# A change to a kernel

A Trainium2 kernel in raw Bass. Each change is traced through the code before it is run; then its result is given, and at the end why.

## The inputs

The reference program's inputs, by name, type and shape:

~~~text
L0_attn_hidden_states: float32 [2, 1024, 256]
L0_attn_Wq: float32 [2048, 256]
L0_attn_Wk: float32 [2048, 256]
L0_attn_Wv: float32 [2048, 256]
L0_attn_conv_q: float32 [2048, 4]
L0_attn_conv_k: float32 [2048, 4]
L0_attn_conv_v: float32 [2048, 4]
L0_attn_A_log: float32 [16]
L0_attn_dt_bias: float32 [2048]
L0_attn_Wsv: float32 [128, 128]
L0_attn_Wb1: float32 [32, 3]
L0_attn_bb1: float32 [32]
L0_attn_Wb2: float32 [1, 32]
L0_attn_bb2: float32 [1]
L0_attn_Wa1: float32 [32, 3]
L0_attn_ba1: float32 [32]
L0_attn_Wa2: float32 [1, 32]
L0_attn_ba2: float32 [1]
L0_attn_Wg1: float32 [128, 256]
L0_attn_Wg2: float32 [2048, 128]
L0_attn_bg2: float32 [2048]
L0_attn_norm_w: float32 [128]
L0_attn_Wo: float32 [256, 2048]
L0_ffn_w1: float32 [704, 256]
L0_ffn_w2: float32 [704, 256]
L0_ffn_w3: float32 [256, 704]
L1_attn_Wq: float32 [2048, 256]
L1_attn_Wk: float32 [512, 256]
L1_attn_Wv: float32 [512, 256]
L1_attn_Wo: float32 [256, 2048]
L1_attn_bo: float32 [256]
L1_ffn_w_gate_up: float32 [2048, 256]
L1_ffn_w_down: float32 [256, 1024]
L2_attn_wq: float32 [256, 256]
L2_attn_bq: float32 [256]
L2_attn_wk: float32 [256, 32]
L2_attn_bk: float32 [32]
L2_attn_wv: float32 [256, 32]
L2_attn_bv: float32 [32]
L2_attn_wo: float32 [256, 256]
L2_attn_bo: float32 [256]
L2_ffn_gate_weight: float32 [16, 256]
L2_ffn_fc_up_blocks_scale: float32 [16, 16, 128]
L2_ffn_fc_up_global_scale: float32 [1]
L2_ffn_fc_down_blocks_scale: float32 [16, 8, 256]
L2_ffn_fc_down_global_scale: float32 [1]
L2_ffn_fc_up_qweights: int32 [16, 256, 128]
L2_ffn_fc_down_qweights: int32 [16, 128, 256]
L3_attn_qkv_w: float32 [6144, 256]
L3_attn_out_w: float32 [256, 2048]
L3_attn_gate_w: float32 [2048, 256]
L3_attn_norm_w: float32 [2048]
L3_ffn_router_w: float32 [8, 256]
L3_ffn_w_gate: float32 [8, 256, 176]
L3_ffn_w_up: float32 [8, 256, 176]
L3_ffn_w_down: float32 [8, 176, 256]
L3_ffn_sw_gate: float32 [256, 704]
L3_ffn_sw_up: float32 [256, 704]
L3_ffn_sw_down: float32 [704, 256]
L3_ffn_shared_gate_w: float32 [256]
~~~

## The kernel

This version passes the check below. Parts that the changes do not touch are left out, as marked.

~~~python
from contextlib import ExitStack
import numpy as np
import concourse.bass as bass
from concourse import mybir
ALU = mybir.AluOpType
ACT = mybir.ActivationFunctionType
F32 = mybir.dt.float32
I32 = mybir.dt.int32
AX = mybir.AxisListType.X
ds = bass.ds
P = 128
B, S, D = 2, 1024, 256
NT = B * S // P
KD = D // P
GRP = 512
# ... lines 16 to 18 left out
class Chain:
    def __init__(self, eng, sem, base):
        self.eng, self.sem, self.base, self.n, self.at = eng, sem, base, 0, {}
    def did(self, instruction, *step):
        instruction.then_inc(self.sem, 1)
        self.n += 1
        self.at[step] = self.n
        return self.n
    def after(self, *step):
        self.need(self.at[step])
    def need(self, step):
        self.eng.wait_ge(self.sem, self.base + step)
    def link(self, instruction):
        self.need(self.did(instruction))
def bc(ap, axis, n):
    v = ap.unsqueeze(axis)
    shape = list(v.shape)
    shape[axis] = n
    return v.to_broadcast(shape)
# ... lines 38 to 47 left out
def load_and_norm(nc, T, ins):
    with ExitStack() as c:
        sb = lambda n, s: c.enter_context(nc.sbuf_tensor("n0" + n, s, F32))
# ... lines 51 to 60 left out
        with nc.Block() as block:
# ... lines 62 to 68 left out
            def _(dve):
# ... lines 70 to 75 left out
                def normalise(g):
                    dve.wait_ge(squared, C * (g + 1))
                    nc.vector.tensor_scalar(var[:, g], var[:, g], 1.0 / D, 1e-5, ALU.mult, ALU.add).then_inc(var_ready, 1)
                    dve.wait_ge(rstd_ready, g + 1)
                    nc.vector.tensor_tensor(group(xn, g), group(xn, g), bc(rstd[:, g], 2, D), ALU.mult).then_inc(xn_ready, 1)
# ... lines 81 to 126 left out
BW = 1 << BL
# ... lines 128 to 137 left out
def delta_attention(nc, T, ins):
    with ExitStack() as c:
        sb = lambda n, s: c.enter_context(nc.sbuf_tensor("d_" + n, s, F32))
# ... lines 141 to 148 left out
        half = sb("half", [P, 1])
# ... lines 150 to 167 left out
        tot = sb("tot", [P, 2, 2 * GRP])
# ... lines 169 to 183 left out
        act_steps, pool_steps, dve_steps = sem("act_steps"), sem("pool_steps"), sem("dve_steps")
# ... lines 185 to 216 left out
        band = lambda r: slice(r * BW, (r + 1) * BW)
# ... lines 218 to 221 left out
        tok = lambda u: ((u % 2) * 2 + (u // 2) % 2) * GRP
# ... lines 223 to 233 left out
        with nc.Block() as block:
# ... lines 235 to 251 left out
            def _(pe):
# ... lines 253 to 257 left out
                def products(u, lv):
                    h = 1 << lv
                    if lv < BL:
                        out = lpd[:, 0:P].rearrange("p (x c m h) -> p x c m h", x=2, c=NC, h=h)
                        moving = kq[:, u % 2].rearrange("p x (c r m two h) -> p x c r m two h", c=NC, r=NB, two=2, h=h)
                        for k in range(NC):
                            for r in range(NB):
                                last = nc.tensor.matmul(out[band(r), :, k], kF[:, u % 2, blk(k, r)], moving[:, :, k, r, :, 1], start=True, stop=True,
                                                        tile_position=(0, BW * r), skip_group_check=True)
# ... lines 267 to 272 left out
                def in_blocks(at_col, left, right, blocks, shift_in, shift_out):
                    for k in range(NC):
                        for r in blocks:
                            i, o = band(r + shift_in), band(r + shift_out)
                            last = nc.tensor.matmul(xy[o, at_col + k * BW:at_col + (k + 1) * BW], left(i, k, r), right(i, k, r), start=True, stop=True,
                                                    tile_position=(i.start, o.start), skip_group_check=True)
# ... lines 279 to 284 left out
                for t in range(TURNS):
# ... lines 286 to 292 left out
                    if (u := unit(t, 3)) is not None:
# ... lines 294 to 296 left out
                        for j in range(8):
                            r, e = j % 4, j // 4
                            last = nc.tensor.matmul(fr[32 * r:32 * r + 32, 3, :], pick[:, e], sqs[:, j] if j < 7 else osq[:], start=(e == 0), stop=(e == 1),
                                                    tile_position=(0, 32 * r), skip_group_check=True)
# ... lines 301 to 1021 left out
def feed_forward(nc, T, name, NTL, kind, w, weigh=None, blocks=None, prepare=None, raw=None, ternary=False, out=None, norms=NG):
    parts = 1 if kind == "relu2" else 2
# ... lines 1024 to 1026 left out
    with ExitStack() as c:
        sb = lambda n, s: c.enter_context(nc.sbuf_tensor(name + n, s, F32))
# ... lines 1029 to 1037 left out
        pg, py = psum("pg", [P, 2, parts, GRP]), psum("py", [P, 2, GRP])
# ... lines 1039 to 1049 left out
        with nc.Block() as block:
# ... lines 1051 to 1153 left out
            def _(dve):
# ... lines 1155 to 1173 left out
                def normalise(g):
                    dve.wait_ge(rstd_ready, g + 1)
                    nc.vector.tensor_tensor(xn[:], xn[:], bc(rstd[:], 2, D), ALU.mult).then_inc(xn_ready, 1)
# ... lines 1177 to 1217 left out
QT = S // P
RISE = [7, 0, 6, 1, 5, 2, 4, 3]
def causal_attention(nc, T, ins):
    with ExitStack() as c:
        sb = lambda n, s: c.enter_context(nc.sbuf_tensor("c_" + n, s, F32))
        sem = stage_semaphores(nc, c, "c_")
        wqo, wkv = sb("wqo", [P, 3, 2 * D]), sb("wkv", [P, 2, 2 * D])
        mask, bias = sb("mask", [P, P]), sb("bias", [P, D])
        kT, vt = sb("kT", [P, 2, S]), sb("vt", [P, 2, QT, P])
        qT = sb("qT", [P, 2, S])
        nmax, rsum, rinv = sb("nmax", [P, 4]), sb("rsum", [P, 4]), sb("rinv", [P, 4])
        pr, pT = sb("pr", [P, 2, S]), sb("pT", [P, 2, S])
        oT = sb("oT", [P, 2, P])
# ... lines 1231 to 1233 left out
        sc, tp, po, py = psum("sc", [P, 2, 2, GRP]), psum("tp", [P, 2, GRP]), psum("po", [P, GRP]), psum("py", [P, GRP])
# ... lines 1235 to 1237 left out
        sc_mm, diag, maxed, expd, rec = sem("sc_mm"), sem("diag"), sem("maxed"), sem("expd"), sem("rec")
# ... lines 1239 to 1242 left out
        HEADS, GROUPS = B * H1, B * KV1
        STEPS = HEADS * QT
# ... lines 1245 to 1267 left out
        with nc.Block() as block:
# ... lines 1269 to 1285 left out
            def _(pe):
# ... lines 1287 to 1290 left out
                def keys(s, g):
# ... lines 1292 to 1303 left out
                def queries(h, g):
                    pe.wait_ge(head_loaded[h % 3], 16 * (h // 3) + 16)
                    k, x0 = bank(query_at[h, g]), batch(h) * S + g * GRP
                    for kd in range(KD):
                        last = nc.tensor.matmul(tp[:, k, :], wqo[:, h % 3, kd * P:(kd + 1) * P], T.xnT[:, kd, x0:x0 + GRP], start=(kd == 0), stop=(kd == KD - 1))
                    last.then_inc(tp_mm, 1)
# ... lines 1310 to 1365 left out
            def _(act):
                def arrived(use):
                    act.wait_ge(tp_mm, use + 1)
                    return use % 2
                def keys(s, g):
                    if s >= 2:
                        act.wait_ge(sc_mm, 4 * QT * (s - 1))
                    k = arrived(key_at[s, g])
                    nc.scalar.activation(kT[:, s % 2, g * GRP:(g + 1) * GRP], tp[:, k, :], ACT.Copy).then_inc(tp_read, 1)
                def values(s, g):
                    if s >= 2:
                        act.wait_ge(o_mm, 4 * QT * (s - 1))
                    k = arrived(value_at[s, g])
                    nc.scalar.activation(vt[:, s % 2, 4 * g:4 * g + 4].rearrange("p t d -> p (t d)"), tp[:, k, :], ACT.Copy).then_inc(tp_read, 1)
                def queries(h, g):
                    if h >= 2:
                        act.wait_ge(sc_mm, QT * (h - 1))
                    k = arrived(query_at[h, g])
                    nc.scalar.activation(qT[:, h % 2, g * GRP:(g + 1) * GRP], tp[:, k, :], ACT.Copy).then_inc(tp_read, 1)
                def probs(n):
                    w = (tile(n) + 1) * P
                    act.wait_ge(maxed, n + 1)
# ... lines 1388 to 1393 left out
                def heads_out(n):
# ... lines 1395 to 1397 left out
                    nc.scalar.activation(oT[:, n % 2], po[:, 0:P], ACT.Copy).then_inc(o_ready, 1)
# ... lines 1399 to 1407 left out
                for kd, into in enumerate((po, py)):
                    act.wait_ge(turned, kd + 1)
                    nc.scalar.activation(T.xnT[:, kd, LAST], into[:], ACT.Copy).then_inc(copied, 1)
                for n in range(STEPS):
# ... lines 1412 to 1414 left out
                    for k in range(chunks(n)):
# ... lines 1416 to 1419 left out
                        nc.scalar.activation(pT[:, n % 2, k * GRP:k * GRP + w], tp[:, b, 0:w], ACT.Copy).then_inc(tp_read, 1)
# ... lines 1421 to 1431 left out
            def _(pool):
# ... lines 1433 to 1436 left out
                nc.gpsimd.tensor_tensor(T.x[:], T.x[:], bc(bias[:], 1, NT), ALU.add).then_inc(biased, 1)
            @block.vector
            def _(dve):
# ... lines 1440 to 1443 left out
                nc.vector.tensor_tensor(xn[:], xt, bc(mean[:], 2, D), ALU.subtract).then_inc(centred, 1)
# ... lines 1445 to 1448 left out
                nc.vector.tensor_tensor(xn[:], xn[:], bc(rstd[:], 2, D), ALU.mult).then_inc(xn_ready, 1)
                dve.wait_ge(consts, 32)
                def row_max(n):
# ... lines 1452 to 1458 left out
                    nc.vector.tensor_reduce(nmax[:, n % 4:n % 4 + 1], sc[:, n % 2].rearrange("p k n -> p (k n)")[:, 0:(t + 1) * P], AX, ALU.max, negate=True).then_inc(maxed, 1)
# ... lines 1460 to 1479 left out
def two_best(nc, ch, E, p, rest, key, sel, both, top, tot, order, weights, floor, parts=(0, 1, 2, 3)):
    TTS = lambda o, a, b, op: ch.link(nc.vector.tensor_tensor(o, a, b, op))
    def pick():
        ch.link(nc.vector.tensor_reduce(top[:], rest[:], AX, ALU.max))
        TTS(key[:], rest[:], bc(top[:], 2, E), ALU.is_equal)
        TTS(key[:], key[:], bc(order[:, 16 - E:16], 1, NT), ALU.mult)
        ch.link(nc.vector.tensor_reduce(top[:], key[:], AX, ALU.max))
        TTS(sel[:], key[:], bc(top[:], 2, E), ALU.is_equal)
    if 0 in parts:
        ch.link(nc.vector.tensor_reduce(tot[:], p[:], AX, ALU.add))
        ch.link(nc.vector.reciprocal(tot[:], tot[:]))
        TTS(p[:], p[:], bc(tot[:], 2, E), ALU.mult)
        ch.link(nc.vector.tensor_copy(rest[:], p[:]))
    if 1 in parts:
        pick()
        ch.link(nc.vector.tensor_copy(both[:], sel[:]))
        ch.link(nc.vector.tensor_scalar(sel[:], sel[:], 2.0, None, ALU.mult))
        TTS(rest[:], rest[:], sel[:], ALU.subtract)
    if 2 in parts:
        pick()
        TTS(both[:], both[:], sel[:], ALU.add)
    if 3 in parts:
        TTS(p[:], p[:], both[:], ALU.mult)
        ch.link(nc.vector.tensor_reduce(tot[:], p[:], AX, ALU.add))
        if floor:
            ch.link(nc.vector.tensor_scalar(tot[:], tot[:], floor, None, ALU.add))
        ch.link(nc.vector.reciprocal(tot[:], tot[:]))
        TTS(weights[:], p[:], bc(tot[:], 2, E), ALU.mult)
H2, G2, D2 = 16, 2, 16
PAD = 32
ONE = 16.0
def rotary_attention(nc, T, ins):
    with ExitStack() as c:
        sb = lambda n, s: c.enter_context(nc.sbuf_tensor("r_" + n, s, F32))
        sem = stage_semaphores(nc, c, "r_")
        W = D + 2 * G2 * D2
        NR = H2 + G2
        wqkv, bqkv = sb("wqkv", [P, KD, W]), sb("bqkv", [P, W])
        wo, bo = sb("wo", [P, KD, D]), sb("bo", [P, D])
        cos, sin = sb("cos", [P, QT, D2]), sb("sin", [P, QT, D2])
        lin = sb("lin", [P, 4, W])
        rc, rs = sb("rc", [P, 4, NR, D2]), sb("rs", [P, 4, NR, D2])
# ... lines 1522 to 1528 stand in the diff
        pT = sb("pT", [P, 3, 4, GRP])
        oT = sb("oT", [P, 2, 4, GRP])
        otok, rinv, oall = sb("otok", [P, 2, H2, PAD]), sb("rinv", [P, 2, H2]), sb("oall", [P, 2, D])
        oallT, ys = sb("oallT", [P, 2, KD, P]), sb("ys", [P, 2, D])
        ps = c.enter_context(nc.psum_tensor("r_ps", [P, 7, GRP], F32))
        out_ps = c.enter_context(nc.psum_tensor("r_out", [P, GRP], F32))
        loaded, late_loaded, zeroed, made, biased, v_ready = sem("loaded"), sem("late_loaded"), sem("zeroed"), sem("made"), sem("biased"), sem("v_ready")
        rows_mm, rows_read = sem("rows_mm"), sem("rows_read")
        cols_mm, cols_read = sem("cols_mm"), sem("cols_read")
        rc_ready, rs_ready, qp_ready, kp_ready = sem("rc"), sem("rs"), sem("qp"), sem("kp")
        maxed, av_mm, evacuated = sem("maxed"), sem("av_mm"), sem("evac")
        inverted, scaled, added = sem("inverted"), sem("scaled"), sem("added")
        logits_mm, logits_ready, softplus_ready, less_max, exp_ready = (sem("logits_mm"), sem("logits_ready"), sem("softplus"), sem("less_max"),
# ... lines 1542 to 1587 stand in the diff
                for dst, name in ((wqkv, "w2qkv"), (bqkv, "b2qkv"), (sin, "sin"), (cos, "cos")):
                    sp.dma_start(dst[:], ins[name]).then_inc(loaded, 16)
                for dst, name in ((wo, "w2o"), (bo, "b2o"), (gw, "gate2"), (order, "order")):
                    sp.dma_start(dst[:], ins[name]).then_inc(late_loaded, 16)
            @block.gpsimd
            def _(pool):
                nc.gpsimd.memset(qp[:, 0:4], 0.0).then_inc(zeroed, 1)
                pool.wait_ge(zeroed, 1)
                pool.wait_ge(loaded, 64)
                for t in range(NT):
                    if t < 12:
                        nc.gpsimd.memset(qp[:, t + 4], 0.0).then_inc(zeroed, 1)
                    pool.wait_ge(rows_read, t + 1)
                    lq = lin[:, t % 4, 0:NR * D2].rearrange("p (h d) -> p h d", d=D2)
# ... lines 1602 to 1604 left out
                    nc.gpsimd.tensor_tensor(rs[:, t % 4, :, 0:8], lq[:, :, 8:16], sin[:, t % QT:t % QT + 1, 0:8].to_broadcast([P, NR, D2 // 2]), ALU.mult).then_inc(rs_ready, 1)
                    pool.wait_ge(rs_ready, t + 1)
                    pool.wait_ge(rc_ready, t + 1)
                    nc.gpsimd.tensor_tensor(qp[:, t, :, 0:D2], rc[:, t % 4, 0:H2], rs[:, t % 4, 0:H2], ALU.add).then_inc(qp_ready, 1)
                pool.wait_ge(late_loaded, 64)
                nc.gpsimd.tensor_tensor(T.x[:], T.x[:], bc(bo[:], 1, NT), ALU.add).then_inc(biased, 1)
                pool.wait_ge(biased, 1)
                for t in range(NT):
                    pool.wait_ge(cols_read, y_slot[t] + 1)
                    nc.gpsimd.tensor_tensor(T.x[:, t, :], T.x[:, t, :], ys[:, t % 2, :], ALU.add).then_inc(added, 1)
                pool.wait_ge(added, NT)
            @block.tensor
            def _(pe):
                row, col = 0, 0
                pe.wait_ge(loaded, 64)
                def into_cols():
                    nonlocal col
                    if col_before[col] is not None:
                        pe.wait_ge(cols_read, col_before[col] + 1)
                    col += 1
# ... lines 1625 to 1632 stand in the diff
                    k = into_cols()
                    for j in range(4):
                        last = nc.tensor.transpose(ps[:, k, j * P:(j + 1) * P], qp[:, t, 4 * j:4 * j + 4].rearrange("p h d -> p (h d)"), T.ident[:])
                    last.then_inc(cols_mm, 1)
                def keys_transposed(t):
                    k = into_cols()
# ... lines 1639 to 1644 stand in the diff
                        for kd in range(KD):
# ... lines 1646 to 1669 stand in the diff
                        k = into_cols()
                        for j in range(4):
                            last = nc.tensor.transpose(ps[:, k, j * P:(j + 1) * P], oT[:, (t // 4) % 2, j, (t % 4) * P:(t % 4 + 1) * P], T.ident[:])
                        last.then_inc(cols_mm, 1)
                    elif part == 1:
                        pe.wait_ge(scaled, t + 1)
                        k = into_cols()
                        for kd in range(KD):
                            last = nc.tensor.transpose(ps[:, k, kd * P:(kd + 1) * P], oall[:, t % 2, kd * P:(kd + 1) * P], T.ident[:])
                        last.then_inc(cols_mm, 1)
                    else:
                        pe.wait_ge(cols_read, oT_slot[t] + 1)
                        k = into_cols()
# ... lines 1683 to 1731 stand in the diff
                    finish(t, 1)
                for t in range(12, 16):
                    finish(t, 2)
            @block.scalar
            def _(act):
                col = 0
                def from_cols():
                    nonlocal col
                    act.wait_ge(cols_mm, col + 1)
                    col += 1
                    return col_bank[col - 1]
                def queries(t):
                    k = from_cols()
                    nc.scalar.activation(qT[:, :, tok(t)], ps[:, k, :].rearrange("p (j i) -> p j i", j=4), ACT.Copy, scale=1.0 / D2).then_inc(cols_read, 1)
                def values(t):
                    act.wait_ge(rows_read, t + 1)
                    if t == 0:
                        act.wait_ge(made, 4)
                    nc.scalar.activation(v1[:, t, :, 0:D2], lin[:, t % 4, NR * D2:W].rearrange("p (g d) -> p g d", g=G2), ACT.Copy).then_inc(v_ready, 1)
                values(0)
                values(1)
                for t in range(NT):
                    if t + 2 < NT:
                        values(t + 2)
# ... lines 1756 to 1764 stand in the diff
                    k = from_cols()
                    if part == 0:
                        if t >= 2:
                            act.wait_ge(scaled, t - 1)
                        nc.scalar.activation(otok[:, t % 2].rearrange("p h d -> p (h d)"), ps[:, k, :], ACT.Copy).then_inc(cols_read, 1)
                    elif part == 1:
                        if t >= 2:
                            act.wait_ge(cols_mm, y_slot[t - 2] + 1)
                        nc.scalar.activation(oallT[:, t % 2].rearrange("p k i -> p (k i)"), ps[:, k, 0:D], ACT.Copy).then_inc(cols_read, 1)
                    else:
# ... lines 1775 to 1809 stand in the diff
                    finish(t, 1)
                for t in range(12, 16):
                    finish(t, 2)
            @block.vector
            def _(dve):
                row = 0
                nc.vector.memset(kp[:], 0.0).then_inc(made, 1)
                nc.vector.memset(v1[:], 0.0).then_inc(made, 1)
                dve.wait_ge(made, 2)
                nc.vector.memset(kp[:, :, :, :, D2:D2 + 1], ONE).then_inc(made, 1)
                nc.vector.memset(v1[:, :, :, D2:D2 + 1], 1.0).then_inc(made, 1)
                dve.wait_ge(loaded, 64)
                dve.wait_ge(made, 4)
                def keys(t):
                    dve.wait_ge(rs_ready, t + 1)
                    dve.wait_ge(rc_ready, t + 1)
                    if t >= 4:
                        dve.wait_ge(cols_mm, 2 * (t - 4) + 2)
                    nc.vector.tensor_tensor(kp[:, t % 4, :, :, 0:D2], bc(rc[:, t % 4, H2:NR], 2, 4), bc(rs[:, t % 4, H2:NR], 2, 4), ALU.add).then_inc(kp_ready, 1)
                for t in range(NT):
                    dve.wait_ge(rows_mm, t + 1)
# ... lines 1831 to 1834 left out
                    nc.vector.tensor_tensor(lin[:, t % 4], ps[:, row_pair(t), 0:W], bqkv[:], ALU.add).then_inc(rows_read, 1)
                    dve.wait_ge(rows_read, t + 1)
                    nc.vector.tensor_tensor(rs[:, t % 4, :, 8:16], lin[:, t % 4, 0:NR * D2].rearrange("p (h d) -> p h d", d=D2)[:, :, 0:8],
                                            sin[:, t % QT:t % QT + 1, 8:16].to_broadcast([P, NR, D2 // 2]), ALU.mult)
                    nc.vector.tensor_tensor(rc[:, t % 4], lin[:, t % 4, 0:NR * D2].rearrange("p (h d) -> p h d", d=D2),
                                            cos[:, t % QT:t % QT + 1, :].to_broadcast([P, NR, D2]), ALU.mult).then_inc(rc_ready, 1)
                    if t:
                        keys(t - 1)
                keys(NT - 1)
                row = NT
                ch = Chain(dve, dve_steps, 0)
                def normalise(t):
                    dve.wait_ge(cols_read, o_slot[t] + 1)
                    if t >= 2:
                        dve.wait_ge(cols_mm, oT_slot[t - 2] + 1)
# ... lines 1850 to 1882 stand in the diff
NU3 = H3 // 2
E_Q, E_K, E_G, E_V, E_O, E_DEC, E_QD, E_KD, E_CD, E_NW, E_END = 0, 256, 512, 768, 1024, 1280, 1536, 1664, 1792, 1793, 1794
def decay_attention(nc, T, ins):
    with ExitStack() as c:
        sb = lambda n, s: c.enter_context(nc.sbuf_tensor("e_" + n, s, F32))
        sem = stage_semaphores(nc, c, "e_")
        wts = sb("wts", [P, 3, E_END])
        qkT, gT = sb("qkT", [P, 2, 2, GRP]), sb("gT", [P, 2, GRP])
        qdT, v = sb("qdT", [P, 2, GRP]), sb("v", [P, 2, 4, P])
        kvd, at = sb("kvd", [P, 2, 4, P]), sb("at", [P, 2, 2, 4, P])
        mid = sb("mid", [P, 2, 3, P])
        carry = sb("carry", [P, 2, NU3, P])
        osq, og = sb("osq", [P, 2, GRP]), sb("og", [P, 2, GRP])
# ... lines 1896 to 1898 left out
        gw, order = sb("gw", [P, KD, E3 + 1]), sb("order", [P, E2])
        lg, e1, p, key, sel, both = [sb(n, [P, NT, E3]) for n in ("lg", "e1", "p", "key", "sel", "both")]
        top, tot, zs = sb("top", [P, NT]), sb("tot", [P, NT]), sb("zs", [P, NT])
        pj = c.enter_context(nc.psum_tensor("e_pj", [P, 2, GRP], F32))
        md = c.enter_context(nc.psum_tensor("e_md", [P, 3, GRP], F32))
        po = c.enter_context(nc.psum_tensor("e_po", [P, GRP], F32))
        py = c.enter_context(nc.psum_tensor("e_py", [P, 2, GRP], F32))
# ... lines 1906 to 1911 left out
        gate_loaded, logits_ready, exp_ready, shared_ready, dve_steps = sem("gate_loaded"), sem("logits"), sem("exp"), sem("shared"), sem("dve_steps")
        CG = E3 + 1
        ROUTE = 3 * NU3 + 1
        tiles_at = {0: (0, 8), 1: (8, 12), 2: (12, 16)}
        NGR = B * S // GRP
        N = NGR * NU3
        w_of = lambda n: wts[:, n % 3]
        tk = lambda k: slice(k * P, (k + 1) * P)
        hf = lambda a: slice(a * D3, (a + 1) * D3)
        md_slot = lambda n: 4 * n + max(0, (n - 1) // NU3)
        with nc.Block() as block:
            @block.sync
            def _(sp):
                for n in range(N):
# ... lines 1926 to 1928 left out
                    if n == 2:
                        sp.dma_start(gw[:], ins["gate3"]).then_inc(gate_loaded, 16)
                        sp.dma_start(order[:], ins["order"]).then_inc(gate_loaded, 16)
            @block.tensor
            def _(pe):
                slot = 0
                def into_mid():
                    nonlocal slot
                    if slot >= 3:
                        pe.wait_ge(md_read, slot - 2)
                    slot += 1
                    return (slot - 1) % 3
                for n in range(N + 2):
# ... lines 1942 to 1994 left out
                    if 0 <= u < N:
# ... lines 1996 to 2001 left out
                        for k in range(4):
                            for a in range(2):
                                last = nc.tensor.matmul(po[hf(a), tk(k)], v[:, u % 2, k, hf(a)], at[:, u % 2, a, k, :], start=(k == 0), stop=(first and k == 0),
                                                        tile_position=(0, a * D3), skip_group_check=True)
                        for k in range(1 if first else 0, 4):
                            for a in range(2):
                                s_k = mid[hf(a), u % 2, k - 1, hf(a)] if k else carry[hf(a), gu % 2, hu, hf(a)]
                                last = nc.tensor.matmul(po[hf(a), tk(k)], s_k, qdT[hf(a), u % 2, tk(k)], start=False, stop=True,
                                                        tile_position=(a * D3, a * D3), skip_group_check=True)
# ... lines 2011 to 2019 left out
            def _(act):
                for n in range(N + 1):
                    if n < N:
# ... lines 2023 to 2030 left out
                        nc.scalar.activation(gT[:, n % 2, :], pj[:, 0, :], ACT.Tanh, scale=0.5).then_inc(pj_read, 1)
# ... lines 2032 to 2082 left out
            def _(dve):
                ch = Chain(dve, dve_steps, 0)
                for n in range(N + 2):
# ... lines 2086 to 2088 left out
                    if u >= 0 and u % NU3 == NU3 - 1:
# ... lines 2090 to 2092 left out
                        if gu in tiles_at:
                            t0, t1 = tiles_at[gu]
                            logits = md[:, s0 % 3, 4 + t0 * CG:4 + t1 * CG].rearrange("p (t e) -> p t e", e=CG)
# ... lines 2096 to 2162 left out
        sb = lambda n, s: c.enter_context(nc.sbuf_tensor(n, s, F32))
        T = Resident()
        T.x, T.xnT = sb("x_res", [P, NT, D]), sb("xnT", [P, KD, B * S])
        T.ident, T.ones, T.mhalf = sb("ident", [P, P]), sb("ones", [P, P]), sb("mhalf", [P, 1])
        T.ins = ins
        T.ternary = sb("ternary", [P, 3])
        T.w2, T.w3, T.shared = sb("w2", [P, NT, E2]), sb("w3", [P, NT, E3]), sb("shared", [P, NT, 2])
        T.out = out
        early = c.enter_context(ExitStack())
        T.f0w, T.f0sums = [early.enter_context(nc.sbuf_tensor(n, s, F32)) for n, s in (("f0w", [P, F0, 3 * D]), ("f0sums", [P, F0 + 1, 3]))]
# ... lines 2173 to 2179 left out
E2, E3 = 16, 8
# ... lines 2181 to 2216 left out
def layout(v):
# ... lines 2218 to 2287 left out
    both = lambda experts, shared: np.concatenate([l3f(experts).transpose(0, 2, 1).reshape(-1, D), l3f(shared).T])
# ... lines 2289 to 2302 left out
~~~

## The check

Each version is built for the chip and then run in the instruction-level simulator with its race detector on. The run must end, and the outputs must be finite and agree with the reference within bounds. A version can fail by a data race, a semaphore race, a deadlock, NaN or inf, wrong values, a read of memory that it has not written, or a refusal by the build. The simulator fills memory that was never written with NaN and refuses most reads of bytes that still belong to an earlier tile. The race detector takes semaphore waits and drains, with what follows from them, as order. Queue order serves between TensorE's matmuls and transposes, except in the row-tile case below; on another engine it does not order a compute instruction's write after an earlier compute instruction's read, whatever the distance. It also counts as data races, when nothing orders them, two engines on one PSUM bank and 32-partition quadrant, reads included; two matmuls from different row tiles of one tiling mode into one bank and quadrant; and two Pool instructions in which different Q7 cores both read or both write the same 16 partitions, the cores being counted from each operand's start partition. A wait on an engine's compute instruction covers its earlier compute instructions. Most reads of SBUF or PSUM bytes last written under another tensor's name are refused, padding included.

## Change 1, to the kernel above

~~~diff
--- before.py
+++ after.py
@@ -1522,7 +1522,7 @@
         qp, kp = sb("qp", [P, NT, H2, PAD]), sb("kp", [P, 4, G2, 4, PAD])
         qT, kT = sb("qT", [P, 4, B * S]), sb("kT", [P, G2, B * S])
         v1 = sb("v1", [P, NT, G2, PAD])
-        nm = sb("nm", [P, 2, 2, H2])
+        nm = sb("nm", [P, 2, 4, 2, 4])
         gw, order = sb("gw", [P, KD, E2]), sb("order", [P, E2])
         lg, e1, p, key, sel, both = [sb(n, [P, NT, E2]) for n in ("lg", "e1", "p", "key", "sel", "both")]
         top, tot = sb("top", [P, NT]), sb("tot", [P, NT])
@@ -1542,46 +1542,49 @@
                                                                         sem("exp_ready"))
         act_steps, dve_steps = sem("act_steps"), sem("dve_steps")
         band = lambda i: slice(i * PAD, (i + 1) * PAD)
-        NP1 = 4 * QT * 2
-        STEPS = 64
+        UNITS = B * S // GRP * 4
+        ROWS = 16 * UNITS
+        BEHIND = 22
+        ALL = ROWS + BEHIND
         tok = lambda t: slice(t * P, (t + 1) * P)
-        FIRST_ROWS = NT + STEPS
+        grp = lambda G: slice(G * GRP, (G + 1) * GRP)
+        row_pair = lambda use: 2 * (use % 2)
+        turned_unit = lambda s: s // 16 - 1 if s % 16 == 3 and 1 <= s // 16 <= UNITS else None
+        def finished_tile(s):
+            c = s - BEHIND
+            if c >= 4 * 16 and c < ROWS and c % 16 in (7, 11, 15):
+                return 4 * (c // 64 - 1) + (c // 16) % 4, (c % 16 - 7) // 4
+            return None
         col_bank, col_before = [], []
         def add_cols(bank):
             before = max([u for u, k in enumerate(col_bank) if k == bank], default=None)
             col_bank.append(bank)
             col_before.append(before)
-        def row_pair(use):
-            if NT <= use < FIRST_ROWS:
-                return 2 * ((use - NT) % 3)
-            return 2 * (use % 2)
-        def row_before(use):
-            return max((u for u in range(use) if row_pair(u) == row_pair(use)), default=None)
-        exp_slot, o_slot, oT_slot, y_slot = {}, {}, {}, {}
-        slot = 2 * NT
-        last_group = None
-        for G in range(5):
-            if G == 4:
-                last_group = slot
-            for s in range(STEPS):
-                if G:
-                    if s % 2 == 0:
-                        exp_slot[32 * (G - 1) + s // 2] = slot
-                    slot += 2
-                slot += G < 4 and s >= 16 and s % 16 == 5
-                if G >= 2 and s % 16 in (1, 7, 13):
-                    (o_slot, oT_slot, y_slot)[(s % 16) // 6][4 * (G - 2) + s // 16] = slot
-                    slot += 1
-            slot += G < 4
+            return len(col_bank) - 1
+        exp_slot, turn_slot, o_slot, oT_slot, y_slot = {}, {}, {}, {}, {}
+        middle = lambda: add_cols(4 + len(col_bank) % 3)
+        late = lambda: add_cols((len(col_bank) - last_slot) % 7)
+        for use in range(2 * NT):
+            middle()
+        last_slot = None
+        for s in range(ALL):
+            if s == ROWS:
+                last_slot = len(col_bank)
+            take = middle if s < ROWS else late
+            c = s - BEHIND
+            if c >= 0:
+                first_use = take()
+                take()
+                if c % 2 == 0:
+                    exp_slot[c // 2] = first_use
+            if turned_unit(s) is not None:
+                turn_slot[turned_unit(s)] = take()
+            if finished_tile(s) is not None:
+                t, part = finished_tile(s)
+                (o_slot, oT_slot, y_slot)[part][t] = take()
         for part in range(3):
             for t in range(12, 16):
-                (o_slot, oT_slot, y_slot)[part][t] = slot
-                slot += 1
-        for use in range(slot):
-            if use >= last_group:
-                add_cols((use - last_group) % 6)
-            else:
-                add_cols(6 if 2 * NT <= use < 2 * NT + 4 else 4 + use % 3)
+                (o_slot, oT_slot, y_slot)[part][t] = late()
         with nc.Block() as block:
             @block.sync
             def _(sp):
@@ -1625,8 +1628,8 @@
                     return col_bank[col - 1]
                 def into_rows():
                     nonlocal row
-                    if row_before(row) is not None:
-                        pe.wait_ge(rows_read, row_before(row) + 1)
+                    if row >= 2:
+                        pe.wait_ge(rows_read, row - 1)
                     row += 1
                     return row_pair(row - 1)
                 def heads_transposed(t):
@@ -1639,6 +1642,18 @@
                     for g in range(G2):
                         last = nc.tensor.transpose(ps[:, k, g * P:(g + 1) * P], kp[:, t % 4, g].rearrange("p h d -> p (h d)"), T.ident[:])
                     last.then_inc(cols_mm, 1)
+                def unit_turned(u):
+                    G, j = divmod(u, 4)
+                    pe.wait_ge(maxed, u + 1)
+                    k = into_cols()
+                    for i in range(4):
+                        last = nc.tensor.transpose(ps[:, k, i * P:(i + 1) * P], qp[:, 4 * G + i, 4 * j:4 * j + 4].rearrange("p h d -> p (h d)"), T.ident[:])
+                    last.then_inc(cols_mm, 1)
+                def logits(t):
+                    for kd in range(KD):
+                        last = nc.tensor.matmul(out_ps[:, t * E2:(t + 1) * E2], T.xnT[:, kd, tok(t)], gw[:, kd], start=(kd == 0), stop=(kd == KD - 1))
+                    if t == NT - 1:
+                        last.then_inc(logits_mm, 1)
                 for t in range(NT + 2):
                     if t < NT:
                         r = into_rows()
@@ -1646,24 +1661,34 @@
                             last = nc.tensor.matmul(ps[:, r, 0:W], T.xnT[:, kd, tok(t)], wqkv[:, kd], start=(kd == 0), stop=(kd == KD - 1))
                         last.then_inc(rows_mm, 1)
                     if t >= 2:
+                        if t == 2:
+                            pe.wait_ge(late_loaded, 64)
+                        logits(t - 2)
                         pe.wait_ge(qp_ready, t - 1)
                         heads_transposed(t - 2)
                         pe.wait_ge(kp_ready, t - 1)
                         keys_transposed(t - 2)
                 pe.wait_ge(cols_read, 2 * NT)
-                pe.wait_ge(late_loaded, 64)
-                def outputs(G, n, h, last=1):
-                    N, j, kt, b = 32 * G + n, n // 8, n % 8, G // 2
-                    x = slice(h * 2 * P, (last + 1) * 2 * P)
+                def outputs(N, h):
+                    u, kt = divmod(N, 8)
+                    G, j = divmod(u, 4)
+                    x = slice(h * 2 * P, (h + 1) * 2 * P)
                     if h == 0:
                         pe.wait_ge(cols_read, exp_slot[N] + 4)
-                        if kt == 0 and (G or j):
-                            pe.wait_ge(evacuated, 4 * G + j)
+                        if N == 0:
+                            pe.wait_ge(logits_ready, 1)
+                        if kt == 0 and u:
+                            pe.wait_ge(evacuated, u)
                     for i in range(4):
-                        product = nc.tensor.matmul(out_ps[band(i), x], v1[:, b * QT + kt, j // 2, :], pT[:, N % 3, i, x],
-                                                start=(kt == 0 and h == 0), stop=(kt == 7 and last == 1), tile_position=(0, i * PAD))
-                    if last:
-                        product.then_inc(av_mm, 1)
+                        last = nc.tensor.matmul(out_ps[band(i), x], v1[:, G // 2 * QT + kt, j // 2, :], pT[:, N % 3, i, x],
+                                                start=(kt == 0 and h == 0), stop=(kt == 7 and h == 1), tile_position=(0, i * PAD))
+                    if h:
+                        last.then_inc(av_mm, 1)
+                def columns(c, w):
+                    (G, j), kt, i = divmod(c // 16, 4), c % 16 // 2, 2 * (c % 2) + w
+                    k = into_cols()
+                    nc.tensor.matmul(ps[:, k, :], kT[band(i), j // 2, tok(G // 2 * QT + kt)], qT[band(i), j, grp(G)], start=True, stop=True,
+                                     tile_position=(i * PAD, 0)).then_inc(cols_mm, 1)
                 def finish(t, part):
                     if part == 0:
                         pe.wait_ge(evacuated, 4 * (t // 4) + 4)
@@ -1683,49 +1708,39 @@
                         for kd in range(KD):
                             last = nc.tensor.matmul(ps[:, k, 0:D], oallT[:, t % 2, kd], wo[:, kd], start=(kd == 0), stop=(kd == KD - 1))
                         last.then_inc(cols_mm, 1)
-                for G in range(5):
-                    for s in range(STEPS):
-                        if G < 4:
-                            t, j, half, i0 = 4 * G + s // 16, (s % 16) // 4, (s // 2) % 2, 2 - 2 * (s % 2)
-                            r = into_rows()
+                for s in range(ALL):
+                    c = s - BEHIND
+                    if s == ROWS:
+                        pe.wait_ge(rows_read, row)
+                    if s < ROWS:
+                        (G, j), x = divmod(s // 16, 4), s % 16
+                        t, half, i0 = 4 * G + x // 4, x // 2 % 2, 2 - 2 * (x % 2)
+                        if c >= 0 and c % 16 == 0:
+                            pe.wait_ge(cols_read, turn_slot[c // 16] + 1)
+                        r = into_rows()
                         for w in range(2):
-                            if G < 4:
-                                keys = slice((t // QT) * S + half * GRP, (t // QT) * S + (half + 1) * GRP)
-                                last = nc.tensor.matmul(ps[:, r + w, :], qT[band(i0 + w), j, tok(t)], kT[band(i0 + w), j // 2, keys], start=True, stop=True,
-                                                        tile_position=((i0 + w) * PAD, 0))
-                                if w:
-                                    last.then_inc(rows_mm, 1)
-                            if G:
-                                n, i, b = s // 2, 2 * (s % 2) + w, (G - 1) // 2
-                                jj, kt = n // 8, n % 8
-                                k = into_cols()
-                                nc.tensor.matmul(ps[:, k, :], kT[band(i), jj // 2, tok(b * QT + kt)], qT[band(i), jj, (G - 1) * GRP:G * GRP], start=True, stop=True,
-                                                 tile_position=(i * PAD, 0)).then_inc(cols_mm, 1)
-                        if G < 4 and s >= 16 and s % 16 == 5:
-                            pe.wait_ge(maxed, 4 * G + s // 16)
-                            heads_transposed(4 * G + s // 16 - 1)
-                        if G in (1, 2, 3) and s >= 4:
-                            outputs(G - 1, s // 2 - 2, s % 2, s % 2)
-                        if G == 4 and s % 2 == 1 and s >= 5:
-                            outputs(G - 1, s // 2 - 2, 0)
-                        if G == 4 and s % 2 == 1 and s < 32:
-                            t = s // 2
-                            for kd in range(KD):
-                                last = nc.tensor.matmul(ps[:, 6, t * E2:(t + 1) * E2], T.xnT[:, kd, tok(t)], gw[:, kd], start=(kd == 0), stop=(kd == KD - 1))
-                            if t == NT - 1:
-                                last.then_inc(logits_mm, 1)
-                        if G >= 2 and s % 16 in (1, 7, 13):
-                            finish(4 * (G - 2) + s // 16, (s % 16) // 6)
-                    if G < 4:
-                        pe.wait_ge(maxed, 4 * G + 4)
-                        heads_transposed(4 * G + 3)
-                    if G:
-                        outputs(G - 1, 30, 0)
-                        outputs(G - 1, 31, 0)
-                    if G < 4:
-                        pe.wait_ge(cols_read, col)
-                    if G in (0, 3):
-                        pe.wait_ge(rows_read, row)
+                            keys = slice((t // QT) * S + half * GRP, (t // QT) * S + (half + 1) * GRP)
+                            last = nc.tensor.matmul(ps[:, r + w, :], qT[band(i0 + w), j, tok(t)], kT[band(i0 + w), j // 2, keys], start=True, stop=True,
+                                                    tile_position=((i0 + w) * PAD, 0))
+                            if w:
+                                last.then_inc(rows_mm, 1)
+                            if c >= 0:
+                                columns(c, w)
+                    elif s % 2 == 0:
+                        if c % 16 == 0:
+                            pe.wait_ge(cols_read, turn_slot[c // 16] + 1)
+                        for w in range(4):
+                            columns(c + w // 2, w % 2)
+                    if c >= 4 and (s < ROWS or s % 2):
+                        for h in ((c % 2,) if s < ROWS else (0, 1)):
+                            outputs(c // 2 - 2, h)
+                    if turned_unit(s) is not None:
+                        unit_turned(turned_unit(s))
+                    if finished_tile(s) is not None:
+                        finish(*finished_tile(s))
+                for N in (ROWS // 2 - 2, ROWS // 2 - 1):
+                    for h in range(2):
+                        outputs(N, h)
                 for t in range(12, 16):
                     finish(t, 0)
                 for t in range(12, 16):
@@ -1756,9 +1771,14 @@
                     queries(t)
                     k = from_cols()
                     nc.scalar.activation(kT[:, :, tok(t)], ps[:, k, 0:2 * P].rearrange("p (j i) -> p j i", j=2), ACT.Copy).then_inc(cols_read, 1)
-                def evacuate(G, j):
-                    act.wait_ge(av_mm, 32 * G + 8 * j + 8)
-                    if G >= 2:
+                def unit_turned(u):
+                    G, j = divmod(u, 4)
+                    k = from_cols()
+                    nc.scalar.activation(qT[:, j, grp(G)], ps[:, k, :], ACT.Copy, scale=1.0 / D2).then_inc(cols_read, 1)
+                def evacuate(u):
+                    G, j = divmod(u, 4)
+                    act.wait_ge(av_mm, 8 * u + 8)
+                    if G >= 2 and j == 0:
                         act.wait_ge(cols_mm, o_slot[4 * (G - 2) + 3] + 1)
                     nc.scalar.activation(oT[:, G % 2, j, :], out_ps[:], ACT.Copy).then_inc(evacuated, 1)
                 def finish(t, part):
@@ -1775,35 +1795,31 @@
                         if t >= 2:
                             act.wait_ge(added, t - 1)
                         nc.scalar.activation(ys[:, t % 2, :], ps[:, k, 0:D], ACT.Copy).then_inc(cols_read, 1)
-                for G in range(5):
-                    for s in range(STEPS):
-                        if G:
-                            N = 32 * (G - 1) + s // 2
-                            for w in range(2):
-                                i = 2 * (s % 2) + w
-                                k = from_cols()
-                                if i == 0 and N >= 3:
-                                    act.wait_ge(av_mm, N - 2)
-                                nc.scalar.activation(pT[:, N % 3, i, :], ps[:, k, :], ACT.Exp).then_inc(cols_read, 1)
-                        if G == 4 and s == 37:
-                            ch = Chain(act, act_steps, 0)
-                            act.wait_ge(logits_ready, 1)
-                            ch.link(nc.scalar.activation(e1[:], lg[:], ACT.Abs))
-                            ch.link(nc.scalar.activation(e1[:], e1[:], ACT.Exp, scale=-1.0))
-                            nc.scalar.activation(e1[:], e1[:], ACT.Ln, bias=T.ones[:, 0:1]).then_inc(softplus_ready, 1)
-                        if G == 4 and s == 43:
-                            act.wait_ge(less_max, 1)
-                            nc.scalar.activation(p[:], p[:], ACT.Exp).then_inc(exp_ready, 1)
-                        if G < 4 and s >= 16 and s % 16 == 5:
-                            queries(4 * G + s // 16 - 1)
-                        if G and s % 16 == 4 and s >= 16:
-                            evacuate(G - 1, s // 16 - 1)
-                        if G >= 2 and s % 16 in (1, 7, 13):
-                            finish(4 * (G - 2) + s // 16, (s % 16) // 6)
-                    if G < 4:
-                        queries(4 * G + 3)
-                    if G:
-                        evacuate(G - 1, 3)
+                ch = Chain(act, act_steps, 0)
+                act.wait_ge(logits_ready, 1)
+                ch.link(nc.scalar.activation(e1[:], lg[:], ACT.Abs))
+                ch.link(nc.scalar.activation(e1[:], e1[:], ACT.Exp, scale=-1.0))
+                nc.scalar.activation(e1[:], e1[:], ACT.Ln, bias=T.ones[:, 0:1]).then_inc(softplus_ready, 1)
+                for s in range(ALL):
+                    c = s - BEHIND
+                    if s == 12:
+                        act.wait_ge(less_max, 1)
+                        nc.scalar.activation(p[:], p[:], ACT.Exp).then_inc(exp_ready, 1)
+                    if c >= 16 and c % 16 == 4:
+                        evacuate(c // 16 - 1)
+                    if c >= 0:
+                        N = c // 2
+                        for w in range(2):
+                            i = 2 * (c % 2) + w
+                            k = from_cols()
+                            if i == 0 and N >= 3:
+                                act.wait_ge(av_mm, N - 2)
+                            nc.scalar.activation(pT[:, N % 3, i, :], ps[:, k, :], ACT.Exp).then_inc(cols_read, 1)
+                    if turned_unit(s) is not None:
+                        unit_turned(turned_unit(s))
+                    if finished_tile(s) is not None:
+                        finish(*finished_tile(s))
+                evacuate(UNITS - 1)
                 for t in range(12, 16):
                     finish(t, 0)
                 for t in range(12, 16):
@@ -1850,33 +1866,35 @@
                     nc.vector.reciprocal(rinv[:, t % 2], otok[:, t % 2, :, D2]).then_inc(inverted, 1)
                     dve.wait_ge(inverted, t + 1)
                     nc.vector.tensor_tensor(oall[:, t % 2].rearrange("p (h d) -> p h d", d=D2), otok[:, t % 2, :, 0:D2], bc(rinv[:, t % 2], 2, D2), ALU.mult).then_inc(scaled, 1)
-                for G in range(5):
-                    for s in range(STEPS):
-                        if G < 4:
-                            t, j, half, i0 = 4 * G + s // 16, (s % 16) // 4, (s // 2) % 2, 2 - 2 * (s % 2)
-                            row += 1
-                            dve.wait_ge(rows_mm, row)
-                            if s % 16 == 0 and t >= 2:
-                                dve.wait_ge(maxed, t - 1)
-                            nc.vector.tensor_reduce(nm[:, t % 2, half, 4 * j + i0:4 * j + i0 + 2], ps[:, row_pair(row - 1):row_pair(row - 1) + 2], AX, ALU.max).then_inc(rows_read, 1)
-                            if s % 16 == 15:
-                                dve.wait_ge(rows_read, row)
-                                nc.vector.tensor_reduce(qp[:, t, :, D2], nm[:, t % 2].rearrange("p a h -> p h a"), AX, ALU.max, negate=True).then_inc(maxed, 1)
-                        if G >= 2 and s % 16 == 4:
-                            normalise(4 * (G - 2) + s // 16)
-                        if G == 4 and s == 33:
-                            dve.wait_ge(logits_mm, 1)
-                            nc.vector.tensor_copy(lg[:], ps[:, 6, 0:NT * E2].rearrange("p (t e) -> p t e", e=E2)).then_inc(logits_ready, 1)
-                        if G == 4 and s == 39:
-                            dve.wait_ge(softplus_ready, 1)
-                            ch.link(nc.vector.tensor_scalar(lg[:], lg[:], 0.0, None, ALU.min))
-                            ch.link(nc.vector.tensor_tensor(lg[:], lg[:], e1[:], ALU.subtract))
-                            ch.link(nc.vector.tensor_reduce(top[:], lg[:], AX, ALU.max))
-                            nc.vector.tensor_tensor(p[:], lg[:], bc(top[:], 2, E2), ALU.subtract).then_inc(less_max, 1)
-                        if G == 4 and s == 45:
-                            dve.wait_ge(exp_ready, 1)
-                            dve.wait_ge(late_loaded, 64)
-                            two_best(nc, ch, E2, p, e1, key, sel, both, top, tot, order, T.w2, 1e-20)
+                dve.wait_ge(logits_mm, 1)
+                nc.vector.tensor_copy(lg[:], out_ps[:, 0:NT * E2].rearrange("p (t e) -> p t e", e=E2)).then_inc(logits_ready, 1)
+                for s in range(ALL):
+                    c = s - BEHIND
+                    if s < ROWS:
+                        u, x = divmod(s, 16)
+                        (G, j), half, i0 = divmod(u, 4), x // 2 % 2, 2 - 2 * (x % 2)
+                        row += 1
+                        dve.wait_ge(rows_mm, row)
+                        if x == 0 and u >= 2:
+                            dve.wait_ge(maxed, u - 1)
+                        nc.vector.tensor_reduce(nm[:, u % 2, x // 4, half, i0:i0 + 2], ps[:, row_pair(row - 1):row_pair(row - 1) + 2], AX, ALU.max).then_inc(rows_read, 1)
+                        if x == 15:
+                            dve.wait_ge(rows_read, row)
+                            nc.vector.tensor_reduce(qp[:, 4 * G:4 * G + 4, 4 * j:4 * j + 4, D2], nm[:, u % 2].rearrange("p t a h -> p t h a"), AX, ALU.max,
+                                                    negate=True).then_inc(maxed, 1)
+                    if 4 * 16 <= c < ROWS and c % 16 == 9:
+                        normalise(4 * (c // 64 - 1) + c // 16 % 4)
+                    if s == 8:
+                        dve.wait_ge(softplus_ready, 1)
+                        ch.link(nc.vector.tensor_scalar(lg[:], lg[:], 0.0, None, ALU.min))
+                        ch.link(nc.vector.tensor_tensor(lg[:], lg[:], e1[:], ALU.subtract))
+                        ch.link(nc.vector.tensor_reduce(top[:], lg[:], AX, ALU.max))
+                        nc.vector.tensor_tensor(p[:], lg[:], bc(top[:], 2, E2), ALU.subtract).then_inc(less_max, 1)
+                    if s == 31:
+                        dve.wait_ge(exp_ready, 1)
+                        dve.wait_ge(late_loaded, 64)
+                    if s in (31, 35, 39, 43):
+                        two_best(nc, ch, E2, p, e1, key, sel, both, top, tot, order, T.w2, 1e-20, parts=((s - 31) // 4,))
                 for t in range(12, 16):
                     normalise(t)
 H3, D3 = 32, 64
~~~

### Trace

1. Hunks in order.
 - `nm` becomes [P,2,4,2,4], 64 fp32 per partition, the same as [2,2,16].
 - The slot schedule is rewritten: UNITS=16, ROWS=256, BEHIND=22, ALL=278, and `turn_slot` is new.
 - `into_rows` uses a fixed distance of two.
 - PE helpers `unit_turned`, `logits` and `columns` are added. Router logits move from `ps` bank 6 to `out_ps`, in the first phase.
 - `outputs` is reindexed by N, and the PE main loop is rewritten.
 - ACT gets `unit_turned`, `evacuate(u)`, the softplus before its loop and the Exp at s == 12.
 - DVE copies `lg` before its loop, reduces per unit, and runs `two_best` in four parts.

2. Do host names break anything? `c = s - BEHIND` rebinds the function's `c`, which was the ExitStack. The `sb` lambda closes over it. Every printed `sb`, `sem` and `psum_tensor` call stands above that loop, and the `with` keeps its own exit. The engine functions assign their own `c`. `late` reads `last_slot` only after s == 256 sets it. Harmless.

3. Do slot order on PE and ACT agree with the table? For each s the table takes two column slots, then turned, then finished.
 - ACT follows this exactly. `evacuate` takes no slot.
 - PE for s < 256 issues `columns(c, 0)`, `columns(c, 1)`, turned, finish.
 - For s ≥ 256, PE issues four columns at even s (c and c+1) and none at odd s. Turned at s=259 and finishes at c%16 in (7, 11, 15) fall on odd s, since 22 is even. At s=258 four are taken, then turned at 259: the same order as the table.
 - `exp_slot[N] + 4` needs four consecutive slots. Turned and finished never fall on even c, so it holds.
 - The tail takes 12 slots, part by part, on both sides.

4. Banks. Can two uses of one bank overlap?
 - Rows use banks 0-3. Use `row` waits `rows_read >= row - 1`, which covers use row-2, the pair's previous one. At s=0 row is 16, so it waits for 15, meaning use 14, a phase-one row in banks 0-1. Correct.
 - Middle slots use 4 + n%3: slot 32 (turned unit 0) goes to bank 6 and waits on its former user through `col_before`.
 - The late phase starts with banks 0-3, whose `col_before` is None. `pe.wait_ge(rows_read, row)` at s == 256 waits for 272, so DVE has read every row. Banks 4-6 keep their `col_before`.
 - Different row tiles into one bank are always separated by such a read wait. In one row step the two tiles go to r and r+1.

5. Does the router conflict with attention in `out_ps`? `logits(t)` writes columns 16t..16t+15, each group closed before the next `start`. The PSUM page of the Trainium skill says `first_mm` clears bits and not data, so finished groups survive. The last group increments `logits_mm`; DVE waits for 1, copies [P,256] and increments `logits_ready`; `outputs` at N == 0 waits on `logits_ready`. `gw` is covered by `late_loaded` 64 at t == 2. Every column the copy reads has been written. That closes it.

6. Accumulation in `outputs`: kt=0, h=0 starts on columns 0-255 of quadrant i and clears the whole bank there, so h=1 without start overwrites columns 256-511. Later kt add. The order h=0 then h=1 holds in the loop, in the late phase and for N=126,127. Coverage: s=254 gives c=232, index 114 h0; s=255 gives 114 h1; s=257 gives 115; s=277 gives 125; then 126 and 127. All 128 are issued once. For kt == 0, `evacuated >= u` protects the unit before.

7. qT and the maxima. Unit u's rows (s=16u..16u+15) read `qT[:, j, tok(t)]` with a zero in row D2. At x=15 DVE waits `rows_read, row`, then reduces [P,4,4,2] to `qp[:, 4G:4G+4, 4j:4j+4, D2]`, a [P,4,4] output.
 - Tile, half and i0 over x=0..15 fill all of nm[u%2]. Reuse at u≥2 waits `maxed, u - 1`.
 - Does that write collide with phase-one transposes reading `qp`? DVE has waited on later `rows_mm`, which covers earlier PE instructions. `unit_turned(u-1)` reads other heads, so no bytes are shared.
 - PE waits `maxed, u + 1` and transposes; ACT overwrites `qT[:, j, grp(G)]` after `cols_mm`, by which time unit u's rows are complete. Unit u+1 uses another (G,j) slice. Columns begin at c=16u with a wait on `turn_slot[u] + 1`, and turned runs at s=16u+19, three steps before s=16u+22. For u=15, s=259 precedes s=262.
 - Values: -max/16 times ONE=16 gives -max, as needed.

8. Deadlock over pT. ACT at c=2N waits `av_mm, N - 2`, so index N-3, which PE issues at c=2N-1. That output waits only on Exp of N-3. In the late phase, index N-3 is likewise issued at odd c=2N-1, before columns 2N. `evacuate(u-1)` at c=16u+4 waits for `av_mm` 8u, index 8u-1, issued at c=16u+3. PE's `outputs(8u, 0)` at c=16u+4 waits on that evacuation, and PE has already fed ACT everything before it. For u=15 in the late phase: index 119 at c=243, evacuate(14) at 244, index 120 at 245. No cycle.

9. Finishes. Tile 0 part 0 runs at c=71 and waits `evacuated` 4; evacuate(3) is at c=68. `normalise(0)` at c=73 waits `o_slot[0]`; PE part 1 at c=75 waits `scaled` 1; part 2 is at 79. ACT's `oT` reuse: evacuate(8) at c=148 waits on `o_slot[3]`, issued at c=119. The `j == 0` restriction is enough because later ACT writes are issued after that wait. The last in-loop tile is 11 (c=247, 251, 255); 12-15 follow evacuate(15), giving `evacuated` 16.

10. Router chain. ACT waits `logits_ready`, fills `e1` and signals softplus. DVE at s=8 waits for it and gives `less_max`; ACT at s=12 waits, then gives `exp_ready`; DVE waits at s=31. DVE reaches s=8 on rows alone, since PE needs ACT first for slots at s=19 and later. PE reaching s=22 needs ACT's s=19, after its s=12. No cycle. `top` is rewritten only after `exp_ready`, which follows `less_max`. The parts run 0,1,2,3 at 31,35,39,43, and every `two_best` instruction ends in a linked wait. `order` is covered by `late_loaded`.

11. Removed waits: the per-group `cols_read, col` and `rows_read, row`. Their work is now done by `col_before`, the turn_slot wait and the wait at s == 256. pT reuse keeps its `av_mm` wait at i == 0, which covers i=1..3 by ACT order.

12. Weighing. No open fault remains. The riskiest new access is late-phase columns writing banks 0-3, closed by `pe.wait_ge(rows_read, row)` at s == ROWS; next is the router's use of `out_ps`, closed by `pe.wait_ge(logits_ready, 1)`. The forecast is a pass.

Verdict before the run: it passes the check (chance of passing: 88 in 100).

### Result

The version passed the check. It also gave the right result on a Trainium2 chip.

## Why change 1 passed

A near version failed with a data race:

~~~text
PsumBankConflict: PSUM bank conflict (core 0): Activation READ(r_out) and the earlier PE WRITE(r_out) both use PSUM bank 7, partitions 0-31, and nothing orders them: the earlier instruction is PE instruction #24570 and engine Activation is only synchronized with PE instructions through #24569.
Prior Instruction I-54224 :  PE Matmult out=[dt.float32@r_out_set+256:[[512, 32], [1, 256]]] in=[dt.float32@r_pT_set+2304:[[6144, 128], [1, 256]], dt.float32@r_v1_set+448:[[1024, 128], [1, 32]]] start_tensor_calc=False stop_tensor_calc=True tile_size=(128, 32) tile_position=(0, 0) 
[cut]
~~~

From that version to this one (the hunks that bear on the fault; 2 others are left out):

~~~diff
--- before.py
+++ after.py
@@ -1678,10 +1678,11 @@
                         if N == 0:
                             pe.wait_ge(logits_ready, 1)
-                    if kt == 0 and u:
-                        pe.wait_ge(evacuated, 2 * (u - 1) + h + 1)
+                        if kt == 0 and u:
+                            pe.wait_ge(evacuated, u)
                     for i in range(4):
                         last = nc.tensor.matmul(out_ps[band(i), x], v1[:, G // 2 * QT + kt, j // 2, :], pT[:, N % 3, i, x],
                                                 start=(kt == 0 and h == 0), stop=(kt == 7 and h == 1), tile_position=(0, i * PAD))
-                    last.then_inc(av_mm, 1)
+                    if h:
+                        last.then_inc(av_mm, 1)
                 def columns(c, w):
                     (G, j), kt, i = divmod(c // 16, 4), c % 16 // 2, 2 * (c % 2) + w
@@ -1775,11 +1776,10 @@
                     k = from_cols()
                     nc.scalar.activation(qT[:, j, grp(G)], ps[:, k, :], ACT.Copy, scale=1.0 / D2).then_inc(cols_read, 1)
-                def evacuate(u, h):
+                def evacuate(u):
                     G, j = divmod(u, 4)
-                    x = slice(h * 2 * P, (h + 1) * 2 * P)
-                    act.wait_ge(av_mm, 16 * u + 15 + h)
-                    if G >= 2 and j == 0 and h == 0:
+                    act.wait_ge(av_mm, 8 * u + 8)
+                    if G >= 2 and j == 0:
                         act.wait_ge(cols_mm, o_slot[4 * (G - 2) + 3] + 1)
-                    nc.scalar.activation(oT[:, G % 2, j, x], out_ps[:, x], ACT.Copy).then_inc(evacuated, 1)
+                    nc.scalar.activation(oT[:, G % 2, j, :], out_ps[:], ACT.Copy).then_inc(evacuated, 1)
                 def finish(t, part):
                     k = from_cols()
@@ -1814,14 +1814,11 @@
                             k = from_cols()
                             if i == 0 and N >= 3:
-                                act.wait_ge(av_mm, 2 * (N - 3) + 2)
+                                act.wait_ge(av_mm, N - 2)
                             nc.scalar.activation(pT[:, N % 3, i, :], ps[:, k, :], ACT.Exp).then_inc(cols_read, 1)
-                    if c >= 16 and c % 16 == 3:
-                        evacuate(c // 16 - 1, 0)
                     if turned_unit(s) is not None:
                         unit_turned(turned_unit(s))
                     if finished_tile(s) is not None:
                         finish(*finished_tile(s))
-                for h in range(2):
-                    evacuate(UNITS - 1, h)
+                evacuate(UNITS - 1)
                 for t in range(12, 16):
                     finish(t, 0)
~~~

The place where it could most easily have broken is the evacuation of `out_ps`: a tensor of one bank that PE accumulates in two column halves while ACT copies it out.

In the near version `evacuate(u, 0)` waited `act.wait_ge(av_mm, 16 * u + 15 + h)`, so it started after the h=0 product of kt=7 while PE still wrote h=1. The message shows that: ACT reads `r_out`, and PE writes at offset 256 with start False and stop True, unordered beyond instruction #24569. The offsets (`v1` 448 = 7·64, `pT` 2304 = 2048+256) fit N=7, h=1, i=0. Disjoint columns do not help; the PSUM page and the check both go by bank and quadrant.

Here `av_mm` counts only h=1, and `evacuate(u)` waits `8 * u + 8`, so both halves of all eight key tiles are done. The return direction is `pe.wait_ge(evacuated, u)` under `h == 0`, before either half of the next unit. The near version's `2 * (u - 1) + h + 1` would likely have let h=0 overwrite while ACT still read the other half; no run shows that pair.

The trace in hindsight. The forecast was right. Steps 6 and 8 decided it: `evacuated >= u` and "`av_mm` 8u, index 8u-1, issued at c=16u+3" recount correctly. Step 12 ranked other accesses as riskier and did not name the half-bank hazard.

False words:
- Step 4, "a phase-one row in banks 0-1": it writes `ps[:, r, 0:W]` with W=320, so use 14 fills bank 0 only.
- Step 8, "waits only on Exp of N-3": where N-3 is a multiple of 8 it also waits `evacuated` (for u above 0), and index 0 waits `logits_ready`.
- Step 10, "PE needs ACT first for slots at s=19": slot 32 needs slot 29's read, already covered by `cols_read` 32. ACT's loop is first needed at s=22.

The pass settles, for the simulator, the late columns in banks 0-3.

To carry over. When one PSUM bank is filled in column halves and copied out by another engine, check that the copy waits for the last matmul of both halves, and that the next unit's first write to either half waits for the whole copy.
